# A change to a kernel

A Trainium2 kernel in raw Bass. Each change is traced through the code before it is run; then its result is given, and at the end why.

## The inputs

From the reference program:

~~~python
kernel_name = 'mk_macaron_d2_jaxref_r8_8a33c1'
~~~

The reference program's inputs, by name, type and shape:

~~~text
L0_attn_x: float32 [4, 512, 128]
L0_attn_in_proj_w: float32 [512, 128]
L0_attn_conv_w: float32 [256, 1, 4]
L0_attn_conv_b: float32 [256]
L0_attn_x_proj_w: float32 [33, 256]
L0_attn_dt_proj_w: float32 [256, 1]
L0_attn_dt_proj_b: float32 [256]
L0_attn_A_log: float32 [256, 16]
L0_attn_D: float32 [256]
L0_attn_out_proj_w: float32 [128, 256]
L0_ffn_w1_w: float32 [512, 128]
L0_ffn_w1_s: float32 [512]
L0_ffn_w2_w: float32 [512, 128]
L0_ffn_w2_s: float32 [512]
L0_ffn_h1_w: float32 [512, 512]
L0_ffn_h1_s: float32 [512]
L0_ffn_h2_w: float32 [512, 512]
L0_ffn_h2_s: float32 [512]
L0_ffn_w3_w: float32 [128, 512]
L0_ffn_w3_s: float32 [128]
L1_attn_Wq: float32 [128, 1024]
L1_attn_bq: float32 [1024]
L1_attn_Wkv: float32 [128, 256]
L1_attn_bkv: float32 [256]
L1_attn_Wo: float32 [1024, 128]
L1_ffn_gate_w: float32 [64, 128]
L1_ffn_gate_bias: float32 [64]
L1_ffn_Wg: float32 [64, 88, 128]
L1_ffn_Wu: float32 [64, 88, 128]
L1_ffn_Wd: float32 [64, 128, 88]
L1_ffn_Sg: float32 [176, 128]
L1_ffn_Su: float32 [176, 128]
L1_ffn_Sd: float32 [128, 176]
~~~

## The kernel

This version passes the check below. Parts that the changes do not touch are left out, as marked.

~~~python
from contextlib import ExitStack
import numpy as np
import concourse.bass as bass
from concourse import mybir
P = 128
T = 512
NB = 4
NT = T * NB
HID = 512
HC = HID // P
DS = 16
MC = 2
HEADS = 8
E, I = 64, 88
NG = 8
CH = E * I // P
PAIRS = CH // 2
NTT = NT // P
EPS = 1e-5
MASKED = 1e30
GONE = -3e38
F32 = mybir.dt.float32
F32R = mybir.dt.float32r
# ... lines 24 to 29 stand in the diff
NCOL = 75
R_GB, R_BV, NROW = 0, 64, 192
K_ID, K_MASK, K_PE, K_TIE, K_ID64, K_ID32, NCONST = 0, 128, 256, 768, 832, 896, 928
W_G, W_U, W_H1, W_H2, W_3, NW = 0, 512, 1024, 3072, 5120, 5632
M_IN, M_X, M_OUT, NM = 0, 512, 578, 834
A_Q, A_K, A_V, A_O, NA = 0, 1024, 1152, 1280, 2304
S_R, S_G, S_U, NS = 0, 64, 240, 416
def program(nc, d):
    ctx = ExitStack()
    with ctx:
        def keeper(stack):
            return lambda name, shape, dt=F32: stack.enter_context(nc.sbuf_tensor(name, shape, dt))
        def sem(name):
            return ctx.enter_context(nc.semaphore(name))
        sb = keeper(ctx)
        x = sb("x", [P, NT])
        with ExitStack() as s:
            m_h = keeper(s)("m_h", [P, 4, T])
            m_hc = keeper(s)("m_hc", [P, 4, T])
        xn_hi = sb("xn_hi", [P, NT], F32R)
        xn_lo = sb("xn_lo", [P, NT], F32R)
        ln_c = sb("ln_c", [P, NT])
        ln_t = sb("ln_t", [P, NT])
        cols = sb("cols", [P, NCOL])
        rows = sb("rows", [P, NROW])
        const = sb("const", [P, NCONST])
        mean_w = sb("mean_w", [P, P])
        rstd = sb("rstd", [P, NTT])
        unused = sb("unused", [P, 24])
        w3_half = sb("w3_half", [P, 1])
        neg_a = sb("neg_a", [P, MC * DS])
        with ExitStack() as layer:
            lb = keeper(layer)
            wh, wl = lb("wh", [P, NW], F32R), lb("wl", [P, NW], F32R)
            with ExitStack() as s:
                fb = keeper(s)
                w_raw = fb("w_raw", [P, NW])
                f_s = fb("f_s", [P, HC, T])
                f_h = fb("f_h", [P, HC, T])
                hid_hi = fb("hid_hi", [P, 3, HC, T], F32R)
                hid_lo = fb("hid_lo", [P, 3, HC, T], F32R)
            with ExitStack() as s:
                fb = keeper(s)
                m_raw = fb("m_raw", [P, 2 * T])
                dt_b = m_raw[:, :].rearrange("p (m t) -> p m t", m=MC)
# ... lines 75 to 82 stand in the diff
                du = fb("du", [P, MC, NT])
# ... lines 84 to 90 stand in the diff
            ah, al = lb("ah", [P, NA], F32R), lb("al", [P, NA], F32R)
            sh, sl = lb("sh", [P, NS], F32R), lb("sl", [P, NS], F32R)
            sd_h, sd_l = lb("sd_h", [I, 2, P], F32R), lb("sd_l", [I, 2, P], F32R)
            with ExitStack() as s:
                fb = keeper(s)
                a_raw = fb("a_raw", [P, NA])
                e_raw = fb("e_raw", [P, 2, 4, P])
                eh, el = fb("eh", [P, 2, 4, P], F32R), fb("el", [P, 2, 3, P], F32R)
                rwt = fb("rwt", [P, NT], F32R)
                s_raw = fb("s_raw", [P, NS])
                sd_raw = fb("sd_raw", [I, 2, P])
                r_s = fb("r_s", [P, NTT, E])
                r_c = fb("r_c", [P, NTT, E])
                r_t = fb("r_t", [P, NTT * E])
                r_u = fb("r_u", [P, NTT * E])
                r_small = fb("r_small", [P, 4, NTT * NG])
                rw_cat = fb("rw_cat", [P, NTT, 2, E])
                e_s = fb("e_s", [P, 4, T])
                e_p = fb("e_p", [P, 2, T])
                e_h = fb("e_h", [P, 4, T])
                e_hi = fb("e_hi", [P, 4, T], F32R)
                e_lo = fb("e_lo", [P, 4, T], F32R)
# ... lines 113 to 127 left out
        ps = ctx.enter_context(nc.psum_tensor("ps", [P, 8, T], F32))
        ident = const[:, K_ID:K_ID + P]
# ... lines 130 to 138 left out
        a_in, a_hi, a_lo = sem("a_in"), sem("a_hi"), sem("a_lo")
        class Signals:
            def __init__(self, sems, base):
                self.sems, self.base = sems, base
            def __getitem__(self, name):
                return self.sems[name]
            def __call__(self, name, n):
                return self.sems[name], self.base[name] + n
        def group(tag, counts, runs):
            sems = {n: sem(f"{tag}_{n}") for n in counts}
            primed.extend(sems.values())
            return [Signals(sems, {n: 1 + k * c for n, c in counts.items()}) for k in range(runs)]
        primed, primed_all = [], sem("primed_all")
        TILES = 2 * NB + CH * NB
        ROUTE_STEPS = 25
        LN = group("ln", dict.fromkeys("mean centred squared var dev inv diag spread normed xn_hi xn_lo".split(), NB), 6)
        F1, F2 = group("ffn", {"gate": 4 * NB, "up": 4 * NB, "silu": 4 * NB, "hidden": 4 * NB, "mid": 8 * NB, "gelu": 8 * NB,
                               "hid_hi": 12 * NB, "hid_lo": 12 * NB, "out": NB, "x_new": NB}, 2)
        E1, E2 = group("moe", {"raw_in0": 32 * PAIRS, "raw_in1": 32 * PAIRS, "small_in": 32, "small_hi": 2, "small_lo": 2,
                               "logits": 2, "scores": 2, "route": ROUTE_STEPS, "routed": 2, "rw_t": 4, "rwt": 4,
                               "spread": CH * NB, "w_hi": 2 * CH, "w_lo": 2 * CH, "x_new": NB}
# ... lines 160 to 167 stand in the diff
        block = ctx.enter_context(nc.Block())
        def end_phase(eng):
            eng.drain().then_inc(phase_end, 1)
        def start_phase(eng, k):
            eng.wait_ge(phase_end, 4 * k)
        def cut(b):
            return slice(b * T, (b + 1) * T)
        def mm3(pe, out, w_hi, w_lo, x_hi, x_lo, start, stop):
            pe.matmul(out, w_hi, x_hi, start=start, stop=False, skip_group_check=True)
            pe.matmul(out, w_hi, x_lo, start=False, stop=False, skip_group_check=True)
            return pe.matmul(out, w_lo, x_hi, start=False, stop=stop, skip_group_check=True)
        def split_hi(act, hi, full):
            return act.activation(hi, full, ACT.Identity)
        def split_lo(eng, lo, full, hi):
            return eng.tensor_tensor(lo, full, hi.bitcast(F32), ALU.subtract)
        loads = []
        def load_table(act, function):
            act.activation(unused[:, len(loads):len(loads) + 1], cols[:, C_EPS:C_EPS + 1], function)
            loads.append(function)
        def ln_pe(pe, L, between=lambda b: None):
            def mean(b):
# ... lines 189 to 215 left out
        def ln_dve(dve, L, between=lambda step: None):
# ... lines 217 to 219 left out
            def diagonal(b):
# ... lines 221 to 224 left out
                dve.scalar_tensor_tensor(ln_t[:, cut(b)].rearrange("p (t n) -> p t n", t=4), ident.unsqueeze(1).broadcast_to([P, 4, P]),
                                         float(P), r.unsqueeze(2).broadcast_to([P, 4, P]), ALU.mult, ALU.mult).then_inc(L["diag"], 1)
            def normalise(b):
                dve.wait_ge(*L("spread", b + 1))
                dve.tensor_tensor(ln_c[:, cut(b)], ln_c[:, cut(b)], ps[:, 4 + b, :], ALU.mult).then_inc(L["normed"], 1)
# ... lines 230 to 275 left out
        def one_mean(pe, L, blk, bank=MEAN_BANK):
            pe.matmul(ps[:, bank, :], mean_w[:, :], x[:, blk], start=True, stop=True).then_inc(L["mean"], 1)
        def one_var(pe, L, b, bank=VAR_BANK):
# ... lines 279 to 282 left out
        def one_spread(pe, L, b, bank=SPREAD_BANK):
            pe.wait_ge(*L("diag", b + 1))
            pe.matmul(ps[:, bank, :], mean_w[:, :], one_t, start=True, stop=True).then_inc(L["spread"], 1)
        def one_centre(dve, L, b, blk, bank=MEAN_BANK):
# ... lines 287 to 289 left out
        def one_diagonal(dve, L, b):
# ... lines 291 to 293 left out
            dve.scalar_tensor_tensor(one_t.rearrange("p (t n) -> p t n", t=4), ident.unsqueeze(1).broadcast_to([P, 4, P]),
                                     float(P), one_r.unsqueeze(2).broadcast_to([P, 4, P]), ALU.mult, ALU.mult).then_inc(L["diag"], 1)
        def one_normalise(dve, L, b, bank=SPREAD_BANK):
            dve.wait_ge(*L("spread", b + 1))
            dve.tensor_tensor(one_c, one_c, ps[:, bank, :], ALU.mult).then_inc(L["normed"], 1)
# ... lines 299 to 301 left out
        def one_deviation(act, L, b, bank=VAR_BANK):
# ... lines 303 to 320 left out
        def ffn_blocks(eng, block_):
            block_(0, cut(0), None, cut(1))
            with eng.Fori(1, NB - 1) as i:
                block_(i, bass.ds(i * T, T), bass.ds((i - 1) * T, T), bass.ds((i + 1) * T, T))
            block_(NB - 1, cut(NB - 1), cut(NB - 2), None)
        def ffn_pe(pe, S, L, N):
# ... lines 327 to 337 left out
            def block_(i, blk, before, following):
                for o in range(HC):
                    u = slice(W_U + o * P, W_U + (o + 1) * P)
                    if before is not None and o == 3:
                        pe.wait_ge(*S("x_new", i))
# ... lines 343 to 366 left out
                for k in range(HC):
# ... lines 368 to 370 left out
                    if following is not None and k < HC - 1:
                        if k == 0:
                            pe.wait_ge(*L("xn_lo", i + 2))
                        gate(following, k)
# ... lines 375 to 380 left out
        def ffn_act(act, S, N):
            def block_(i, blk, before, following):
# ... lines 383 to 398 left out
        def ffn_dve(dve, S, N):
            def split(i, layer_, o):
                q = 4 * layer_ + o
                dve.tensor_copy(hid_hi[:, layer_, o, :], f_h[:, o, :]).then_inc(S["hid_hi"], 1)
                dve.wait_ge(*S("hid_hi", 12 * i + q + 1))
                split_lo(dve, hid_lo[:, layer_, o, :], f_h[:, o, :], hid_hi[:, layer_, o, :]).then_inc(S["hid_lo"], 1)
            def block_(i, blk, before, following):
                for o in range(HC):
                    dve.wait_ge(*S("up", 4 * i + o + 1))
                    dve.wait_ge(*S("silu", 4 * i + o + 1))
                    dve.scalar_tensor_tensor(f_h[:, o, :], ps[:, 4 + o, :], cols[:, C_W2 + o:C_W2 + o + 1], f_s[:, o, :],
                                             ALU.mult, ALU.mult).then_inc(S["hidden"], 1)
                    dve.wait_ge(*S("hidden", 4 * i + o + 1))
                    split(i, 0, o)
                    if before is not None and o == 0:
                        one_centre(dve, N, i - 1, before)
                if before is not None:
                    one_diagonal(dve, N, i - 1)
                    one_normalise(dve, N, i - 1)
                for layer_ in (1, 2):
                    for o in range(HC):
                        dve.wait_ge(*S("gelu", 8 * i + 4 * (layer_ - 1) + o + 1))
                        split(i, layer_, o)
                dve.wait_ge(*S("out", i + 1))
                dve.scalar_tensor_tensor(x[:, blk], ps[:, 3, :], w3_half[:, :], x[:, blk], ALU.mult, ALU.add).then_inc(S["x_new"], 1)
            ffn_blocks(dve, block_)
        def ffn_pool(pool, N):
            with pool.Fori(0, NB - 1) as i:
# ... lines 427 to 433 stand in the diff
        def scan_blocks(eng, item, finish):
            for q in range(HEAD):
                item(0, cut(0), q, False)
            with eng.Fori(0, NB - 1) as i:
                blk, following = bass.ds(i * T, T), bass.ds((i + 1) * T, T)
                for q in range(HEAD, ITEMS):
                    item(i, blk, q, False)
                for q in range(HEAD):
                    item(i + 1, following, q, False)
                    finish(i, blk, q)
            for q in range(HEAD, ITEMS):
                item(NB - 1, cut(NB - 1), q, True)
            for q in range(HEAD):
                finish(NB - 1, cut(NB - 1), q)
        def mix_pe(pe, L):
            def in_proj(i, blk):
                after(pe, "conv", 6 * i)
                after(pe, "sz", 2 * i)
                for o in range(2 * MC):
                    w = slice(M_IN + o * P, M_IN + (o + 1) * P)
                    mm3(pe, ps[:, o, :], mh[:, w], ml[:, w], xn_hi[:, blk], xn_lo[:, blk], True, True)\
                        .then_inc(M["inproj"] if o < MC else M["zproj"], 1)
            def x_proj(i):
                for m in range(MC):
# ... lines 458 to 463 stand in the diff
                    last = mm3(pe, ps[:, 5, :], dtw_hi[:, m, :], dtw_lo[:, m, :], g_hi[:, m, :], g_lo[:, m, :], m == 0, m == MC - 1)
                last.then_inc(M["bcdt"], 1)
            one_mean(pe, L, cut(LAST))
            pe.wait_ge(*M("w_lo", 1))
            in_proj(0, cut(0))
            one_var(pe, L, LAST)
            one_spread(pe, L, LAST)
            pe.wait_ge(*M("dt_w", 2))
            pe.wait_ge(*L("xn_lo", NB))
            with pe.Fori(0, NB - 1) as i:
                in_proj(i + 1, bass.ds((i + 1) * T, T))
                x_proj(i)
            x_proj(NB - 1)
# ... lines 477 to 485 stand in the diff
                if q + SPREAD_AHEAD < ITEMS:
# ... lines 487 to 496 stand in the diff
                pe.matmul(ps[:, 4 + m, :], ident, m_hc[:, q % DEEP, :], start=(n == 0), stop=(n == DS - 1),
                          skip_group_check=True).then_inc(M["y_sum"], 1)
            def finish(i, blk, q):
                if q == 4:
                    after(pe, "x_new", i)
                    for m in range(MC):
                        pe.wait_ge(*M("g_lo", 2 * i + m + 1))
                        w = slice(M_OUT + m * P, M_OUT + (m + 1) * P)
                        last = mm3(pe, ps[:, 6, :], mh[:, w], ml[:, w], g_hi[:, m, :], g_lo[:, m, :], m == 0, m == MC - 1)
                    last.then_inc(M["out"], 1)
            pe.wait_ge(*M("sel_set", 1))
            pe.wait_ge(*M("bc_zero", 1))
# ... lines 509 to 518 stand in the diff
                for m in range(MC):
                    act.wait_ge(*M("inproj", 2 * i + m + 1))
                    after(act, "xc", 2 * (i - 1) + m + 1)
                    act.activation(m_y[:, m, :], ps[:, m, :], ACT.Identity, scale=cols[:, C_CONV + 4 * m + 3:C_CONV + 4 * m + 4],
                                   bias=cols[:, C_CB + m:C_CB + m + 1]).then_inc(M["biased"], 1)
            def silus(i, blk, out, name, source, done, count):
                for m in range(MC):
# ... lines 526 to 535 stand in the diff
                                   bias=cols[:, C_DTB + m:C_DTB + m + 1]).then_inc(M["v"], 1)
            load_table(act, ACT.Silu)
# ... lines 538 to 550 stand in the diff
                act.activation(du[:, :, cut(b)], du[:, :, cut(b)], ACT.Exp).then_inc(M["e"], 1)
            for b in range(NB):
                act.wait_ge(*M("e", b + 1))
                act.activation(du[:, :, cut(b)], du[:, :, cut(b)], ACT.Ln, bias=1.0).then_inc(M["ln"], 1)
            act.wait_ge(*M("aexp", 2))
            def item(i, blk, q, last):
                n, m = q // MC, q % MC
                if q == 0:
                    act.wait_ge(*M("dt_b", i + 1))
# ... lines 560 to 569 stand in the diff
                    for m in range(MC):
                        act.wait_ge(*M("gated", 2 * i + m + 1))
                        split_hi(act, g_hi[:, m, :], m_y[:, m, :]).then_inc(M["g_hi"], 1)
            scan_blocks(act, item, finish)
        def mix_dve(dve):
            dve.wait_ge(*M("w_lo", 1))
            for half, (src, dst) in enumerate(((mh, dtw_hi), (ml, dtw_lo))):
                v = src[:, M_X:M_X + 66].rearrange("p (m c) -> p m c", m=MC)[:, :, 0:1].bitcast(F32)
                dve.tensor_copy(dst[:, :, :], v.broadcast_to([P, MC, P])).then_inc(M["dt_w"], 1)
            def conv(i):
                for m in range(MC):
                    dve.wait_ge(*M("biased", 2 * i + m + 1))
                    for s_, j in enumerate((2, 1, 0)):
                        back = 3 - j
                        after(dve, "conv", 6 * i + 3 * m + s_)
                        dve.scalar_tensor_tensor(m_y[:, m, back:T], ps[:, m, 0:T - back], cols[:, C_CONV + 4 * m + j:C_CONV + 4 * m + j + 1],
                                                 m_y[:, m, back:T], ALU.mult, ALU.add).then_inc(M["conv"], 1)
            def split(i, blk):
                for m in range(MC):
                    dve.wait_ge(*M("xc", 2 * i + m + 1))
                    after(dve, "bcdt", i)
                    dve.tensor_copy(g_hi[:, m, :], xc[:, m, blk]).then_inc(M["xc_hi"], 1)
# ... lines 592 to 598 stand in the diff
            conv(0)
            with dve.Fori(0, NB - 1) as i:
                blk = bass.ds(i * T, T)
                split(i, blk)
                conv(i + 1)
                after_proj(i, blk)
            split(NB - 1, cut(NB - 1))
            after_proj(NB - 1, cut(NB - 1))
            dve.wait_ge(*M("aexp", 1))
            dve.tensor_scalar(neg_a[:, :], neg_a[:, :], -1.0, None, ALU.mult).then_inc(M["aexp"], 1)
            def dt_copy(i, blk):
                dve.tensor_copy(dt_b, dt[:, :, blk]).then_inc(M["dt_b"], 1)
            def softplus_end(b):
                dve.wait_ge(*M("ln", b + 1))
                dve.scalar_tensor_tensor(dt[:, :, cut(b)], dt[:, :, cut(b)], 0.0, du[:, :, cut(b)], ALU.max, ALU.add).then_inc(M["dt"], 1)
            def dt_times_xc(b):
                dve.wait_ge(*M("dt", b + 1))
                dve.tensor_tensor(du[:, :, cut(b)], dt[:, :, cut(b)], xc[:, :, cut(b)], ALU.mult).then_inc(M["du"], 1)
            softplus_end(0)
            dve.wait_ge(*M("dt", 1))
            dt_copy(0, cut(0))
            dt_times_xc(0)
            def input_term(i, blk, q):
                n, m = q // MC, q % MC
                bank = ps[:, B_BANKS[q % DEEP], :]
                dve.wait_ge(*M("b_spread", 32 * i + q + 1))
                dve.tensor_tensor(bank, du[:, m, blk], bank, ALU.mult).then_inc(M["db"], 1)
            def item(i, blk, q, last):
                following = bass.ds((i + 1) * T, T)
                if q == ITEMS - 2 and not last:
                    dve.wait_ge(*M("da", 32 * i + ITEMS))
                    dt_copy(i + 1, following)
                if q + 1 < ITEMS:
                    input_term(i, blk, q + 1)
                elif not last:
                    input_term(i + 1, following, 0)
                dve.wait_ge(*M("da", 32 * i + q + 1))
                dve.wait_ge(*M("db", 32 * i + q + 1))
                after(dve, "hc", 32 * i + q + 1 - DEEP)
                dve.tensor_tensor_scan(m_h[:, q % DEEP, :], m_da[:, q % DEEP, :], ps[:, B_BANKS[q % DEEP], :], 0.0,
                                       ALU.mult, ALU.add).then_inc(M["h"], 1)
                if isinstance(i, int) and i == 0 and q < HEAD:
# ... lines 641 to 643 left out
                        dt_times_xc(q // 2 + 1)
                    if q == HEAD - 1:
                        dve.wait_ge(*M("du", NB))
            def finish(i, blk, q):
                if q == 1:
                    for m in range(MC):
                        dve.wait_ge(*M("y_sum", 32 * i + 31 + m))
                        dve.scalar_tensor_tensor(m_y[:, m, :], xc[:, m, blk], cols[:, C_D + m:C_D + m + 1], ps[:, 4 + m, :],
                                                 ALU.mult, ALU.add).then_inc(M["ylin"], 1)
                if q == 2:
                    for m in range(MC):
                        dve.wait_ge(*M("ylin", 2 * i + m + 1))
                        dve.tensor_tensor(m_y[:, m, :], m_y[:, m, :], sz[:, m, blk], ALU.mult).then_inc(M["gated"], 1)
                if q == 4:
                    for m in range(MC):
                        dve.wait_ge(*M("g_hi", 2 * i + m + 1))
                        split_lo(dve, g_lo[:, m, :], m_y[:, m, :], g_hi[:, m, :]).then_inc(M["g_lo"], 1)
                if q == 7:
                    dve.wait_ge(*M("out", i + 1))
                    dve.tensor_tensor(x[:, blk], x[:, blk], ps[:, 6, :], ALU.add).then_inc(M["x_new"], 1)
            dve.wait_ge(*M("du", 1))
# ... lines 665 to 680 stand in the diff
        def moe_pe(pe, S, L, last_block):
            def logits(b):
                if S is E1 and b == 0:
                    pe.wait_ge(*S("small_lo", 1))
                if not last_block and b == 0:
                    pe.wait_ge(*L("centred", NB))
                pe.wait_ge(*L("xn_lo", b + 1))
                for t in range(4 * b, 4 * b + 4):
                    tt = slice(t * P, (t + 1) * P)
                    r = slice(S_R, S_R + E)
                    out = ps[:, t // 8, (t % 8) * E:(t % 8 + 1) * E]
                    pe.matmul(out, xn_hi[:, tt], sh[:, r], start=True, stop=False, skip_group_check=True)
                    pe.matmul(out, xn_hi[:, tt], sl[:, r], start=False, stop=False, skip_group_check=True)
                    last = pe.matmul(out, xn_lo[:, tt], sh[:, r], start=False, stop=True, skip_group_check=True)
                if b % 2 == 1:
                    last.then_inc(S["logits"], 1)
            if last_block:
                one_mean(pe, L, cut(LAST))
                logits(0)
                one_var(pe, L, LAST)
                logits(1)
# ... lines 702 to 709 left out
            def gate_up(t, gh, gl, uh, ul, b, rows_):
                pe.wait_ge(*S("silu", t))
                mm3(pe, ps[0:rows_, 4, :], gh, gl, xn_hi[:, cut(b)], xn_lo[:, cut(b)], True, True).then_inc(S["gate"], 1)
                pe.wait_ge(*S("gated", t))
# ... lines 714 to 762 left out
            with pe.Fori(0, PAIRS - 1) as i:
# ... lines 764 to 770 left out
        def moe_act(act, S):
            act.wait_ge(*S("small_in", 32))
            act.activation(sh[:, :], s_raw[:, :], ACT.Identity).then_inc(S["small_hi"], 1)
            act.activation(sd_h[:, :, :], sd_raw[:, :, :], ACT.Identity).then_inc(S["small_hi"], 1)
        def moe_act_tiles(act, S, attention):
# ... lines 776 to 780 left out
            def gate_up_high(i, c, read):
                act.wait_ge(*S(f"raw_in{c}", 32 * i + 32))
                act.wait_ge(*S("spread", read))
                act.activation(eh[:, c, 1:4, :], e_raw[:, c, 1:4, :], ACT.Identity).then_inc(S["w_hi"], 1)
            def down_high(i, c, read):
                act.wait_ge(*S("down", read))
                act.activation(eh[:, c, 0, :], e_raw[:, c, 0, :], ACT.Identity).then_inc(S["w_hi"], 1)
            def silu(t, buf, rows_):
                act.wait_ge(*S("gate", t + 1))
                if not (isinstance(t, int) and t < 4):
                    act.wait_ge(*S("gated", t - 3))
                act.activation(e_s[0:rows_, buf, :], ps[0:rows_, 4, :], ACT.Silu).then_inc(S["silu"], 1)
            def high(t, buf, rows_):
                act.wait_ge(*S("gated" if rows_ == I else "weighted", t + 1))
# ... lines 795 to 808 left out
            for g in range(4):
                act.wait_ge(*S("rw_t", g + 1))
                act.activation(rwt[:, cut(g)], ps[:, 6 + g % 2, :], ACT.Identity).then_inc(S["rwt"], 1)
# ... lines 812 to 825 left out
            with act.Fori(0, PAIRS - 1) as i:
# ... lines 827 to 833 left out
        def moe_pool_tiles(pool, S, attention):
# ... lines 835 to 861 left out
            with pool.Fori(0, PAIRS - 1) as i:
                pair(i, False)
            pair(PAIRS - 1, True)
        def moe_dve(dve, S):
            def shared_gate(t):
# ... lines 867 to 870 left out
                dve.tensor_tensor(e_h[0:I, t % 4, :], e_s[0:I, t % 4, :], ps[0:I, 5, :], ALU.mult).then_inc(S["gated"], 1)
# ... lines 872 to 887 left out
            bias = rows[:, R_GB:R_GB + E].unsqueeze(1).broadcast_to([P, NTT, E])
# ... lines 889 to 901 left out
            one = [s_.unsqueeze(2) for s_ in small]
# ... lines 903 to 908 left out
            other = g3.unsqueeze(2).broadcast_to([P, NTT, NG, NG])
            own = g3.unsqueeze(3).broadcast_to([P, NTT, NG, NG])
            t4 = r_t[:, :].rearrange("p (t g k) -> p t g k", g=NG, k=NG)
            tie = const[:, K_TIE:K_TIE + E].unsqueeze(1).broadcast_to([P, NTT, E])
# ... lines 913 to 915 left out
            step(dve.scalar_tensor_tensor(u3, t3, 0.0, tie, ALU.is_equal, ALU.mult))
# ... lines 917 to 919 left out
            step(dve.tensor_tensor(c8, c8, small[1].unsqueeze(2).broadcast_to([P, NGT, 8]), ALU.mult))
# ... lines 921 to 928 left out
            step(dve.scalar_tensor_tensor(u3, t3, GONE, r_s[:, :, :], ALU.is_equal, ALU.mult))
# ... lines 930 to 933 left out
            step(dve.scalar_tensor_tensor(t3, u3, 2.5, total.unsqueeze(2).broadcast_to([P, NTT, E]), ALU.mult, ALU.mult))
# ... lines 935 to 938 left out
            def gate(t, buf, rows_):
# ... lines 940 to 942 left out
                dve.tensor_tensor(e_p[0:rows_, buf % 2, :], e_s[0:rows_, buf, :], ps[0:rows_, 5, :], ALU.mult).then_inc(S["gated"], 1)
                dve.wait_ge(*S("gated", t + 1))
                dve.wait_ge(*S("h_lo", t - 3))
            with dve.Fori(0, PAIRS) as i:
                for j in range(PER):
# ... lines 948 to 950 left out
                    dve.tensor_tensor(e_h[:, j % 4, :], e_p[:, j % 2, :], ps[:, 6 + j % 2, :], ALU.mult).then_inc(S["weighted"], 1)
            for b in range(NB):
                dve.wait_ge(*S("down", SHARED + PER * (PAIRS - 1) + NB + b + 1))
                dve.scalar_tensor_tensor(x[:, cut(b)], ps[:, b, :], 0.5, x[:, cut(b)], ALU.mult, ALU.add).then_inc(S["x_new"], 1)
        def moe_load_small(sp, S):
            sp.dma_start(s_raw[:, :], d["l1_small"]).then_inc(S["small_in"], 16)
            sp.dma_start(sd_raw[:, :, :], d["sd"]).then_inc(S["small_in"], 16)
        def moe_load(sp, S):
            def chunk(i, c):
                sp.dma_start(e_raw[:, c, 0:3, :], d["experts"][bass.ds(2 * i + c, 1)].rearrange("a p k n -> p (a k) n"))\
                    .then_inc(S[f"raw_in{c}"], 16)
                sp.dma_start(e_raw[:, c, 3, :], d["pick"][bass.ds(2 * i + c, 1)].rearrange("a p n -> p (a n)"))\
# ... lines 963 to 965 left out
            with sp.Fori(0, PAIRS - 1) as i:
                for c in range(2):
                    sp.wait_ge(*S("w_lo", 4 * i + 2 * c + 2))
# ... lines 969 to 985 left out
        def att_pe(pe, L):
# ... lines 987 to 1052 left out
            def out_proj(i, h):
                pe.wait_ge(*A("o_lo", 8 * i + h + 1))
                if h == 0:
                    pe.wait_ge(*A("x_new", i))
# ... lines 1057 to 1059 left out
            def heads(i, last):
                blk, following = bass.ds(i * T, T), bass.ds((i + 1) * T, T)
                for h in range(HEADS):
# ... lines 1063 to 1067 left out
                    elif h == HEADS - 2 and not last:
                        k_proj(i + 1, following)
                    elif not last:
                        q_proj(i + 1, following, 0)
# ... lines 1072 to 1078 left out
                if not last:
                    q_proj(i + 1, following, 1)
# ... lines 1081 to 1098 left out
            with pe.Fori(0, NB - 1) as i:
                heads(i, False)
            heads(NB - 1, True)
        def att_act(act):
# ... lines 1103 to 1106 left out
            def v_high(i):
                act.wait_ge(*A("v32", i + 1))
                act.wait_ge(*A("o", 8 * i))
                act.activation(v_hi[:, :, :].rearrange("p t n -> p (t n)"), kv32[:, 1, :], ACT.Identity).then_inc(A["v_hi"], 1)
# ... lines 1111 to 1123 left out
            def output(i, h):
# ... lines 1125 to 1127 left out
                act.activation(o32[:, :], ps[:, 6, :], ACT.Identity).then_inc(A["o32"], 1)
# ... lines 1129 to 1131 left out
            def heads(i, last):
                for h in range(HEADS):
# ... lines 1134 to 1136 left out
                    for unit, (_, part, n, _) in enumerate(PT_UNITS):
                        act.wait_ge(*A("pt", 3 * (8 * i + h) + unit + 1))
                        act.wait_ge(*A("o", 8 * i + h))
                        act.activation(pt_hi[:, part, 0:n], pt_psum(unit), ACT.Identity).then_inc(A["pt_hi"], 1)
                    if h < HEADS - 2:
                        q_high(i, h + 2)
                    elif h == HEADS - 1 and not last:
# ... lines 1144 to 1155 left out
            with act.Fori(0, NB - 1) as i:
                heads(i, False)
            heads(NB - 1, True)
        def att_dve(dve, L):
            dve.tensor_copy(idr[:, :], ident).then_inc(A["mask"], 1)
            dve.tensor_copy(maskr[:, :], const[:, K_MASK:K_MASK + P]).then_inc(A["mask"], 1)
            pe_t = const[:, K_PE:K_PE + T]
            dve.tensor_scalar(k_add[:, :], pe_t, cols[:, C_BK:C_BK + 1], -SCALE, ALU.add, ALU.mult).then_inc(A["k_add"], 1)
            dve.wait_ge(*A("k_add", 1))
            def k_full(i):
                dve.wait_ge(*A("kp", i + 1))
                dve.wait_ge(*A("k_lo", i))
                dve.scalar_tensor_tensor(kv32[:, 0, :], ps[:, 5, :], -SCALE, k_add[:, :], ALU.mult, ALU.add).then_inc(A["k32"], 1)
            def v_full(i):
                dve.wait_ge(*A("vp", i + 1))
                dve.wait_ge(*A("v_lo", i))
                dve.tensor_tensor(kv32[:, 1, :].rearrange("p (t n) -> p t n", t=4), ps[:, 0, :].rearrange("p (t n) -> p t n", t=4),
                                  rows[:, R_BV:R_BV + P].unsqueeze(1).broadcast_to([P, 4, P]), ALU.add).then_inc(A["v32"], 1)
# ... lines 1174 to 1184 left out
            def normalise(i, h):
                g = 8 * i + h
                for half, tiles in enumerate(((3, 2), (0, 1))):
# ... lines 1188 to 1191 left out
                    for r in tiles:
                        n = P * (r + 1)
                        dve.tensor_scalar(p32[:, r, 0:n], p32[:, r, 0:n], st[:, h % 2, 2, r:r + 1], None, ALU.mult).then_inc(A["pn"], 1)
            def heads(i, last):
                blk = bass.ds(i * T, T) if not last else cut(i)
                for h in range(HEADS):
# ... lines 1198 to 1200 left out
                    elif h == HEADS - 2 and not last:
                        k_full(i + 1)
                    elif not last:
# ... lines 1204 to 1214 left out
                dve.tensor_tensor(x[:, blk], x[:, blk], ps[:, 7, :], ALU.add).then_inc(A["x_new"], 1)
# ... lines 1216 to 1220 left out
            with dve.Fori(0, NB - 1) as i:
                heads(i, False)
            heads(NB - 1, True)
        def att_pool(pool):
# ... lines 1225 to 1237 left out
            def heads(i, last):
                for h in range(HEADS):
# ... lines 1240 to 1243 left out
                    elif h == HEADS - 1 and not last:
                        k_low(i + 1)
                        q_low(i + 1, 0)
                    if h == 1 and not last:
                        pool.wait_ge(*A("vp", i + 1))
                        pool.tensor_copy(xb_hi[:, :], xn_hi[:, bass.ds((i + 1) * T, T)].bitcast(F32)).then_inc(A["xb_hi"], 1)
                    if h == 3 and not last:
                        pool.tensor_copy(xb_lo[:, :], xn_lo[:, bass.ds((i + 1) * T, T)].bitcast(F32)).then_inc(A["xb_lo"], 1)
                o_low(i, HEADS - 1)
                if not last:
                    v_low(i + 1)
                    q_low(i + 1, 1)
            k_low(0)
            q_low(0, 0)
            v_low(0)
            q_low(0, 1)
            with pool.Fori(0, NB - 1) as i:
                heads(i, False)
            heads(NB - 1, True)
        FFN_CUTS = (W_G, W_H1, W_H2, NW)
        @block.sync
        def _(sp):
            sp.dma_start(x[:, 0:T], d["x"][:, 0:T]).then_inc(loaded, 16)
            sp.dma_start(cols[:, :], d["cols"]).then_inc(loaded, 16)
            sp.dma_start(const[:, 0:P], d["const"][:, 0:P]).then_inc(loaded, 16)
            sp.dma_start(x[:, T:NT], d["x"][:, T:NT]).then_inc(loaded, 16)
            for k in range(3):
                w = slice(FFN_CUTS[k], FFN_CUTS[k + 1])
                sp.dma_start(w_raw[:, w], d["ffn"][:, w]).then_inc(ffn_in[k], 16)
            sp.dma_start(const[:, P:NCONST], d["const"][:, P:NCONST]).then_inc(loaded_late, 16)
            sp.dma_start(rows[:, :], d["rows"]).then_inc(loaded_late, 16)
# ... lines 1275 to 1280 stand in the diff
            sp.dma_start(a_raw[:, :], d["attn"]).then_inc(a_in, 16)
            moe_load(sp, E1)
            start_phase(sp, 5)
            moe_load(sp, E2)
            for b in range(NB):
                sp.wait_ge(*E2("x_new", b + 1))
                sp.dma_start(d["out"][:, cut(b)], x[:, cut(b)]).then_inc(stored, 16)
            sp.wait_ge(stored, 16 * NB)
        @block.tensor
        def _(pe):
            pe.wait_ge(primed_all, 1)
            pe.wait_ge(ones_set, 1)
            pe.wait_ge(loaded, 64)
            ffn_pe(pe, F1, LN[0], LN[1])
            end_phase(pe)
            start_phase(pe, 1)
            mix_pe(pe, LN[1])
            end_phase(pe)
            start_phase(pe, 2)
            ffn_pe(pe, F2, LN[2], LN[3])
            end_phase(pe)
# ... lines 1302 to 1350 left out
        def _(dve):
# ... lines 1352 to 1354 left out
            dve.tensor_scalar(w3_half[:, :], cols[:, C_W3:C_W3 + 1], 0.5, None, ALU.mult).then_inc(ones_set, 1)
# ... lines 1356 to 1382 left out
            start_phase(dve, 4)
            ln_dve(dve, LN[4])
            att_dve(dve, LN[4])
            end_phase(dve)
            start_phase(dve, 5)
            ln_dve(dve, LN[5])
            moe_dve(dve, E2)
            end_phase(dve)
        @block.gpsimd
        def _(pool):
            for signal in primed:
                pool.sem_inc(signal, 1)
            pool.sem_inc(primed_all, 1)
            ln_pool(pool, LN[0])
            pool.wait_ge(w_hi_c, 1)
            split_lo(pool, wl[:, W_H2:NW], w_raw[:, W_H2:NW], wh[:, W_H2:NW]).then_inc(w_split_c, 1)
            pool.wait_ge(*M("raw_in", 16))
            pool.tensor_copy(mh[:, :], m_raw[:, 0:NM]).then_inc(M["w_hi"], 1)
            pool.wait_ge(*M("w_hi", 1))
            split_lo(pool, ml[:, :], m_raw[:, 0:NM], mh[:, :]).then_inc(M["w_lo"], 1)
            ffn_pool(pool, LN[1])
            end_phase(pool)
            start_phase(pool, 1)
            pool.wait_ge(loaded_late, 32)
            pool.memset(bc[4 * DS:P, :].bitcast(F32), 0.0).then_inc(M["bc_zero"], 1)
            pool.wait_ge(*M("bc_zero", 1))
            one_low(pool, LN[1], LAST, cut(LAST))
            mix_pool(pool)
            end_phase(pool)
            start_phase(pool, 2)
            ln_pool(pool, LN[2])
            ffn_pool(pool, LN[3])
            end_phase(pool)
            start_phase(pool, 3)
            moe_pool(pool, E1)
            one_low(pool, LN[3], LAST, cut(LAST))
            moe_pool_tiles(pool, E1, True)
            end_phase(pool)
            start_phase(pool, 4)
            ln_pool(pool, LN[4])
            att_pool(pool)
            end_phase(pool)
            start_phase(pool, 5)
            ln_pool(pool, LN[5])
            moe_pool_tiles(pool, E2, False)
            end_phase(pool)
def constants():
    k = np.zeros((P, NCONST), np.float32)
    p = np.arange(P)
    k[:, K_ID:K_ID + P] = np.eye(P)
# ... lines 1433 to 1439 left out
    k[:2 * 2 * DS, K_ID32:K_ID32 + 2 * DS] = p[:2 * 2 * DS, None] % 32 == np.arange(2 * DS)[None, :]
# ... lines 1441 to 1443 left out
def kernel(**a):
# ... lines 1445 to 1451 left out
        return v.reshape(-1, P).T
    arrays = {
        "x": a[m + "x"].reshape(NT, P).T,
        "ffn": np.concatenate([a[f + "w1_w"].T, a[f + "w2_w"].T, chunks(a[f + "h1_w"].T), chunks(a[f + "h2_w"].T),
                               chunks(a[f + "w3_w"].T)], axis=1),
        "mixer": np.concatenate([a[m + "in_proj_w"].T, chunks(a[m + "x_proj_w"].T), chunks(a[m + "out_proj_w"].T)], axis=1),
        "attn": np.concatenate([a[t + "Wq"], a[t + "Wkv"], chunks(a[t + "Wo"])], axis=1),
        "l1_small": np.concatenate([a[r + "gate_w"].T, a[r + "Sg"].T, a[r + "Su"].T], axis=1),
        "sd": a[r + "Sd"].T.reshape(2, I, P).transpose(1, 0, 2),
        "experts": np.stack([a[r + "Wd"].transpose(0, 2, 1).reshape(CH, P, P),
                             a[r + "Wg"].reshape(CH, P, P).transpose(0, 2, 1),
                             a[r + "Wu"].reshape(CH, P, P).transpose(0, 2, 1)], axis=2),
        "cols": np.concatenate(
            [column(a[f + n]) for n in ("w1_s", "w2_s", "h1_s", "h2_s", "w3_s")]
            + [a[m + "conv_w"].reshape(MC, P, 4).transpose(1, 0, 2).reshape(P, -1), column(a[m + "conv_b"]),
               column(a[m + "dt_proj_w"].reshape(-1)), column(a[m + "dt_proj_b"]), column(a[m + "D"]),
               a[m + "A_log"].reshape(MC, P, DS).transpose(1, 0, 2).reshape(P, -1),
               column(a[t + "bq"]), column(a[t + "bkv"][:P]), np.zeros((P, 1), np.float32)], axis=1),
        "rows": np.concatenate([np.broadcast_to(a[r + "gate_bias"], (P, E)), np.broadcast_to(a[t + "bkv"][P:], (P, P))], axis=1),
    }
    arrays["const"], arrays["pick"] = constants()
# ... lines 1473 to 1478 stand in the diff
    return np.ascontiguousarray(got.T).reshape(NB, T, P)
~~~

## The check

Each version is built for the chip and then run in the instruction-level simulator with its race detector on. The run must end, and the outputs must be finite and agree with the reference within bounds. A version can fail by a data race, a semaphore race, a deadlock, NaN or inf, wrong values, a read of memory that it has not written, or a refusal by the build. The simulator fills memory that was never written with NaN and refuses most reads of bytes that still belong to an earlier tile.

## Change 1, to the kernel above

~~~diff
--- before.py
+++ after.py
@@ -24,6 +24,7 @@
 ACT = mybir.ActivationFunctionType
 ALU = mybir.AluOpType
 AX = mybir.AxisListType.X
+C_RING = 4
 C_W1, C_W2, C_H1, C_H2, C_W3 = 0, 4, 8, 12, 16
 C_CONV, C_CB, C_DTW, C_DTB, C_D = 17, 25, 27, 29, 31
 C_ALOG, C_BQ, C_BK, C_EPS = 33, 65, 73, 74
@@ -75,8 +76,9 @@
                 mh, ml = fb("mh", [P, NM], F32R), fb("ml", [P, NM], F32R)
                 dtw_hi = fb("dtw_hi", [P, MC, P], F32R)
                 dtw_lo = fb("dtw_lo", [P, MC, P], F32R)
-                sel_bc = fb("sel_bc", [P, 2 * DS, P], F32R)
+                sel_bc = fb("sel_bc", [P, DS, P], F32R)
                 bc = fb("bc", [P, NT], F32R)
+                bc_f = fb("bc_f", [2 * DS, 2, T])
                 xc = fb("xc", [P, MC, NT])
                 sz = fb("sz", [P, MC, NT])
                 dt = fb("dt", [P, MC, NT])
@@ -84,7 +86,7 @@
                 g_hi = fb("g_hi", [P, MC, T], F32R)
                 g_lo = fb("g_lo", [P, MC, T], F32R)
                 m_y = fb("m_y", [P, MC, T])
-                m_c = fb("m_c", [P, 2, T])
+                m_c = fb("m_c", [P, C_RING, T])
                 m_da = ln_t[:, :].rearrange("p (k t) -> p k t", k=4)
         with ExitStack() as layer:
             lb = keeper(layer)
@@ -160,8 +162,8 @@
                        | dict.fromkeys("gate up silu gated weighted h_hi h_lo down".split(), TILES), 2)
         M, = group("mix", dict.fromkeys((
             "raw_in w_hi w_lo dt_w sel_set inproj zproj biased conv xc sz xc_hi xc_lo bcdt "
-            "bc_hi bc_lo v nabs e ln dt du b_spread c_spread da db h c_copy hc y_sum ylin "
-            "gated g_hi g_lo out x_new aexp bc_zero dt_b").split(), 0), 1)
+            "bc_hi bc_lo bc_full v nabs e ln dt du b_spread da db h hc y_sum ylin "
+            "gated g_hi g_lo out x_new aexp bc_zero dt_b c_out0 c_out1 c_in0 c_in1 c_in2 c_in3").split(), 0), 1)
         A, = group("att", dict.fromkeys((
             "mask k_add xb_hi xb_lo kp vp k32 k_hi k_lo v32 v_hi v_lo qp q32 q_hi q_lo s "
             "min p inv pn pt pt_hi pt_lo o o32 o_hi o_lo y x_new").split(), 0), 1)
@@ -427,7 +429,7 @@
                 one_low(pool, N, i, bass.ds(i * T, T))
         ITEMS, HEAD = DS * MC, 8
         DEEP = 4
-        B_BANKS, C_BANK, SPREAD_AHEAD = (0, 1, 3, 7), 2, 3
+        B_BANKS, SPREAD_AHEAD = (0, 1, 3, 7), 3
         def after(eng, name, n):
             if not isinstance(n, int) or n > 0:
                 eng.wait_ge(*M(name, n))
@@ -458,6 +460,7 @@
                     pe.wait_ge(*M("xc_lo", 2 * i + m + 1))
                     if m == 0:
                         after(pe, "bc_lo", i)
+                        after(pe, "bc_full", i)
                         after(pe, "v", 2 * i)
                     w = slice(M_X + 33 * m + 1, M_X + 33 * m + 33)
                     mm3(pe, ps[0:2 * DS, 4, :], mh[:, w], ml[:, w], g_hi[:, m, :], g_lo[:, m, :], m == 0, m == MC - 1)
@@ -477,9 +480,6 @@
             def spread_b(i, blk, q):
                 after(pe, "h", 32 * i + q + 1 - DEEP)
                 pe.matmul(ps[:, B_BANKS[q % DEEP], :], sel_bc[:, q // MC, :], bc[:, blk], start=True, stop=True).then_inc(M["b_spread"], 1)
-            def spread_c(i, blk, n):
-                after(pe, "c_copy", 16 * i + n)
-                pe.matmul(ps[:, C_BANK, :], sel_bc[:, DS + n, :], bc[:, blk], start=True, stop=True).then_inc(M["c_spread"], 1)
             def item(i, blk, q, last):
                 n, m = q // MC, q % MC
                 following = bass.ds((i + 1) * T, T)
@@ -487,10 +487,6 @@
                     spread_b(i, blk, q + SPREAD_AHEAD)
                 elif not last:
                     spread_b(i + 1, following, q + SPREAD_AHEAD - ITEMS)
-                if m == 0 and n + 1 < DS:
-                    spread_c(i, blk, n + 1)
-                elif m == 0 and not last:
-                    spread_c(i + 1, following, 0)
                 if n == 0:
                     after(pe, "ylin", 2 * i + m - 1)
                 pe.wait_ge(*M("hc", 32 * i + q + 1))
@@ -509,10 +505,10 @@
             pe.wait_ge(*M("conv", 6 * NB))
             pe.wait_ge(*M("sz", 2 * NB))
             pe.wait_ge(*M("bc_lo", NB))
+            pe.wait_ge(*M("bc_full", NB))
             pe.wait_ge(*M("v", 2 * NB))
             for q in range(SPREAD_AHEAD):
                 spread_b(0, cut(0), q)
-            spread_c(0, cut(0), 0)
             scan_blocks(pe, item, finish)
         def mix_act(act):
             def before_conv(i):
@@ -526,10 +522,12 @@
                     act.wait_ge(*M(done, count * (i * MC + m + 1)))
                     act.wait_ge(phase_end, 4)
                     act.activation(out[:, m, blk], source[:, m, :], ACT.Silu).then_inc(M[name], 1)
-            def after_proj(i, blk):
+            def after_proj(i, blk, slot):
                 act.wait_ge(*M("bcdt", i + 1))
                 act.wait_ge(phase_end, 4)
                 act.activation(bc[0:2 * DS, blk], ps[0:2 * DS, 4, :], ACT.Identity).then_inc(M["bc_hi"], 1)
+                after(act, f"c_out{i % 2}", 16 * (i // 2))
+                act.activation(bc_f[:, slot, :], ps[0:2 * DS, 4, :], ACT.Identity).then_inc(M["bc_full"], 1)
                 for m in range(MC):
                     act.wait_ge(phase_end, 4)
                     act.activation(dt[:, m, blk], ps[:, 5, :], ACT.Identity, scale=cols[:, C_DTW + m:C_DTW + m + 1],
@@ -538,13 +536,13 @@
             before_conv(0)
             silus(0, cut(0), sz, "sz", ps[:, MC:2 * MC, :], "zproj", 1)
             silus(0, cut(0), xc, "xc", m_y, "conv", 3)
-            with act.Fori(0, NB - 1) as i:
-                blk, following = bass.ds(i * T, T), bass.ds((i + 1) * T, T)
+            for i in range(NB - 1):
+                blk, following = cut(i), cut(i + 1)
                 before_conv(i + 1)
                 silus(i + 1, following, sz, "sz", ps[:, MC:2 * MC, :], "zproj", 1)
-                after_proj(i, blk)
+                after_proj(i, blk, i % 2)
                 silus(i + 1, following, xc, "xc", m_y, "conv", 3)
-            after_proj(NB - 1, cut(NB - 1))
+            after_proj(NB - 1, cut(NB - 1), 1)
             act.activation(neg_a[:, :], cols[:, C_ALOG:C_ALOG + MC * DS], ACT.Exp).then_inc(M["aexp"], 1)
             for b in range(NB):
                 act.wait_ge(*M("nabs", b + 1))
@@ -560,10 +558,6 @@
                 after(act, "h", 32 * i + q + 1 - DEEP)
                 act.activation(m_da[:, q % DEEP, :], dt_b[:, m, :], ACT.Exp,
                                scale=neg_a[:, m * DS + n:m * DS + n + 1]).then_inc(M["da"], 1)
-                if m == 1:
-                    act.wait_ge(*M("c_spread", 16 * i + n + 1))
-                    after(act, "hc", 32 * i + 2 * n - 2)
-                    act.activation(m_c[:, n % 2, :], ps[:, C_BANK, :], ACT.Identity).then_inc(M["c_copy"], 1)
             def finish(i, blk, q):
                 if q == 3:
                     after(act, "out", i)
@@ -592,7 +586,7 @@
                     dve.wait_ge(*M("xc_hi", 2 * i + m + 1))
                     split_lo(dve, g_lo[:, m, :], xc[:, m, blk], g_hi[:, m, :]).then_inc(M["xc_lo"], 1)
             def after_proj(i, blk):
-                dve.wait_ge(*M("bc_hi", i + 1))
+                dve.wait_ge(*M("bc_full", i + 1))
                 split_lo(dve, bc[2 * DS:4 * DS, blk], ps[0:2 * DS, 4, :], bc[0:2 * DS, blk]).then_inc(M["bc_lo"], 1)
                 dve.wait_ge(*M("v", 2 * i + 2))
                 dve.scalar_tensor_tensor(du[:, :, blk], dt[:, :, blk], -1.0, dt[:, :, blk], ALU.mult, ALU.min).then_inc(M["nabs"], 1)
@@ -665,16 +659,27 @@
             input_term(0, cut(0), 0)
             scan_blocks(dve, item, finish)
         def mix_pool(pool):
-            pool.tensor_copy(sel_bc[:, :, :], const[:, K_ID32:K_ID32 + 2 * DS].unsqueeze(2).broadcast_to([P, 2 * DS, P]))\
+            pool.tensor_copy(sel_bc[:, :, :], const[:, K_ID32:K_ID32 + DS].unsqueeze(2).broadcast_to([P, DS, P]))\
                 .then_inc(M["sel_set"], 1)
             def item(i, blk, q, last):
                 n = q // MC
                 pool.wait_ge(*M("h", 32 * i + q + 1))
                 if q % MC == 0:
-                    pool.wait_ge(*M("c_copy", 16 * i + n + 1))
+                    pool.wait_ge(*M(f"c_in{n % C_RING}", 16 * (DS // C_RING * i + n // C_RING + 1)))
                 after(pool, "y_sum", 32 * i + q + 1 - DEEP)
-                pool.tensor_tensor(m_hc[:, q % DEEP, :], m_h[:, q % DEEP, :], m_c[:, n % 2, :], ALU.mult).then_inc(M["hc"], 1)
+                pool.tensor_tensor(m_hc[:, q % DEEP, :], m_h[:, q % DEEP, :], m_c[:, n % C_RING, :], ALU.mult).then_inc(M["hc"], 1)
             scan_blocks(pool, item, lambda i, blk, q: None)
+        def mix_load_c(sp):
+            c_rows = d["c_rows"]
+            for b in range(NB):
+                sp.wait_ge(*M("bc_full", b + 1))
+                sp.dma_start(c_rows[:, cut(b)], bc_f[DS:2 * DS, b % 2, :]).then_inc(M[f"c_out{b % 2}"], 16)
+            for b in range(NB):
+                sp.wait_ge(*M(f"c_out{b % 2}", 16 * (b // 2 + 1)))
+                for n in range(DS):
+                    if DS * b + n >= C_RING:
+                        sp.wait_ge(*M("hc", MC * (DS * b + n + 1 - C_RING)))
+                    sp.dma_start(m_c[:, n % C_RING, :], c_rows[n:n + 1, cut(b)].broadcast_to([P, T])).then_inc(M[f"c_in{n % C_RING}"], 16)
         SHARED = 2 * NB
         PER = 2 * NB
         AHEAD = 3
@@ -1275,6 +1280,7 @@
             sp.wait_ge(primed_all, 1)
             sp.wait_ge(w_split, 4)
             sp.dma_start(m_raw[:, 0:NM], d["mixer"]).then_inc(M["raw_in"], 16)
+            mix_load_c(sp)
             start_phase(sp, 2)
             moe_load_small(sp, E1)
             start_phase(sp, 3)
@@ -1473,6 +1479,7 @@
     arrays = {f"in_{k}": np.ascontiguousarray(v) for k, v in arrays.items()}
     nc = bacc.Bacc("TRN2", target_bir_lowering=False, num_devices=1)
     d = {k[3:]: nc.dram_tensor(k, v.shape, F32, kind="ExternalInput").ap() for k, v in arrays.items()}
+    d["c_rows"] = nc.dram_tensor("c_rows", (DS, NT), F32).ap()
     d["out"] = nc.dram_tensor("out", (P, NT), F32, kind="ExternalOutput").ap()
     program(nc, d)
     got = run_bass_kernel_spmd(nc, [arrays], core_ids=[0]).results[0]["out"]
~~~

### Trace

1. The hunks, in order.
 - `C_RING = 4` is added.
 - `sel_bc` shrinks from 32 to 16 selectors, and `bc_f [32, 2, T]` is new.
 - `m_c` grows from 2 to 4 slots.
 - Group M loses `c_spread` and `c_copy`. It gains `bc_full`, `c_out0/1` and `c_in0..3`.
 - `C_BANK` (bank 2) goes.
 - `x_proj` also waits for `bc_full` before bank 4 is rewritten.
 - `spread_c` and its calls go. PE waits for `bc_full` NB before the scan.
 - ACT `after_proj` gains a second read of bank 4 into `bc_f`, and its loop becomes a Python loop.
 - ACT `item` loses the C copy.
 - DVE `after_proj` waits for `bc_full` in place of `bc_hi`.
 - Pool builds 16 selectors, waits for `c_in*` and reads `m_c[n % 4]`.
 - `mix_load_c` on SP stores C rows to DRAM `c_rows` and loads them back broadcast.
 - SP calls it before `start_phase(sp, 2)`, and `c_rows` is declared.

2. Space. `sel_bc` gives back 16·128·4 = 8192 bytes. `bc_f` takes 2·512·4 = 4096 and `m_c` takes 2·512·4 = 4096. The net is 0, so the end of the stack is where it was. Semaphores: M goes from 39 to 44 names. With LN 11, ffn 10, moe 23 and att 30 the groups hold 118, leaving ample room for the loose ones.

3. Several buffers shift by up to 8192 bytes. Is a shifted one written while phase 0 still uses the overlaid FFN memory? `m_raw`, `mh`, `ml` and `dtw_*` precede `sel_bc`, so the early writes keep their addresses. `sel_bc` and the `bc` memset come after Pool's `start_phase(pool, 1)`. `xc`, `sz`, `dt` and `bc` on ACT follow `act.wait_ge(phase_end, 4)`. The new `bc_f` activation has no such wait directly before it, but the `bc_hi` activation two lines up does, and waits execute in program order. `m_y` follows `inproj`, which PE produces after its own phase start. `m_c` is first written after `bc_full`. All are behind the phase end.

4. Values. Bank 4 rows 0..15 are B and 16..31 are C: the old selector for C was `DS + n`. The store takes `bc_f[DS:2 * DS, b % 2, :]`, 16 rows, into `c_rows[:, cut(b)]`, so `c_rows[n]` is C row n. For B, selector n has ones at p = n and n+32 (`p % 32 == n`, p < 64), the hi and lo rows. `sel_bc[:, q // MC, :]` indexes 0..15 at most, inside 16. C is now plain fp32, at least as exact as hi plus lo.

5. The `bc_f` slots. ACT: i=0 slot 0 with count 0, so `after` skips; i=1 slot 1, skipped; i=2 slot 0 waits `c_out0` ≥ 1+16; i=3 slot 1 waits `c_out1` ≥ 17. SP sends b=0 after `bc_full` ≥ 2, b=1 after 3, b=2 after 4, b=3 after 5. Can increments of b=2 stand in for b=0 on `c_out0`? The DMA page warns about two transfers in flight on one semaphore. The b=2 DMA is issued only after `bc_full` 3, which ACT raises only after seeing `c_out0` ≥ 17. Only one is in flight.

6. DRAM round trip. Loads for b wait `c_out{b%2}` ≥ 1 + 16·(b//2+1): 17, 17, 33, 33. That is the full count of the store of `cut(b)`, so the completion semaphore orders write before read, as the Trainium skill's DMA page requires. `c_rows` has no unwritten bytes when read. The source `[1, T]` broadcast to 128 rows repeats only the source, which is permitted; the dtype is F32 on both sides, so SP needs no cast.

7. The `m_c` ring. b=0, n=0..3 go at once. n=4 waits `hc` ≥ 1+2·(4+1−4) = 3: both products of n=0 are done. b=1, n=0: linear 16, waits `hc` 2·13 = 26, the products of linear 12, which used slot 0. Last: linear 63 waits 2·60 = 120, covering linear 59 in slot 3. Pool for (i, n) waits `c_in{n%4}` ≥ 1+16·(4i + n//4 + 1): i=0 n=0 gives 17; n=4 gives 33; i=1 n=0 gives 81, the fifth load of slot 0; i=3 n=15 gives 257, its sixteenth. Counts match. Since Pool saw load k before `hc` let load k+1 go, one transfer per semaphore is in flight. The q=1 product needs no new wait, having followed q=0 on Pool.

8. Could this cycle? SP needs `hc` only of items four n back; those need `h`, `y_sum` and already issued loads. SP first waits for all four `bc_full`, and ACT's waits there need only stores for b=0 and 1, issued as soon as `bc_full` 1 and 2 arrive. Nothing in the projection stage waits for `c_in`. SP has no other phase 1 load to serve, since the next line is `start_phase(sp, 2)`. No cycle.

9. Bank 4 with two ACT reads. DVE reads bank 4 after `bc_full`, so the ACT reads are over. PE rewrites it in `x_proj(i)` after `bc_lo` i and `bc_full` i; for i=0 in the Fori the wait is ≥ 1, met by priming. The scan's `y_sum` use of bank 4 comes after `bc_full` NB. Bank 2 has no scan user any more, and its earlier `zproj` reads are closed by `sz`.

10. DVE dropped `bc_hi`, yet `split_lo` reads `bc[0:2 * DS, blk]` that the `bc_hi` activation wrote. Is that write covered? `bc_full` sits on the next ACT instruction of the same queue. The PSUM page calls the ScalarE queue strict FIFO and says attached increments fire on completion. Strict FIFO execution puts the earlier, equally long write ahead of the later completion, though the pages state completion order outright only for matmuls. The known hazard on one engine is a following instruction reading too early, and here the reader is another engine behind the later completion. This is not firmly closed by a line, but the reading favours order.

11. Removed waits. `c_copy` guarded bank 2 and the two-slot `m_c` only; both uses are gone. ACT's `hc` wait protected `m_c` and moved to SP. `da`, `db`, `h` and `y_sum` guards are untouched. The unrolled ACT loop passes ints: `before_conv(1)` waits `xc` on 2·0+m+1, as before, and `cut` gives the same blocks.

12. Priming and the phase end. `c_out*` and `c_in*` are raised by 1 before `primed_all`, which SP waits for, as with `raw_in`. Every `c_in` load finishes before the Pool product that waits for it, hence before Pool's `end_phase`, so no DMA outlives phase 1.

13. Weighing. Slots, counts, values, space and bank guards agree. The riskiest new access is the DMA overwrite of `m_c[:, n % C_RING, :]`, closed by `sp.wait_ge(*M("hc", MC * (DS * b + n + 1 - C_RING)))`. The remaining doubt is the `bc_hi` write covered only through `bc_full`; if the detector refused it, a data race would come first. The forecast is a pass.

Verdict before the run: it passes the check (chance of passing: 82 in 100).

### Result

The version passed the check. It also gave the right result on a Trainium2 chip.

## Why change 1 passed

A near version failed with a data race:

~~~text
PsumBankConflict: PSUM bank conflict (core 0): DVE READ(ps) and the earlier Activation READ(ps) both use PSUM bank 4, partitions 0-31, and nothing orders them: the earlier instruction is Activation instruction #97 and engine DVE is only synchronized with Activation instructions through #96.
Prior Instruction I-4380 : ACT Activation out=[dt.float32@bc_f_set:[[1024, 32], [1, 512]]] in=[dt.float32@ps_set+2048:[[4096, 32], [1, 512]], 0, 1, 0] func=ActivationFunctionType.Identity  update:S[mix_bc_full]++1
[cut]
~~~

From that version to this one (the hunks that bear on the fault; 4 others are left out):

~~~diff
--- before.py
+++ after.py
@@ -526,5 +527,5 @@
                 act.wait_ge(phase_end, 4)
                 act.activation(bc[0:2 * DS, blk], ps[0:2 * DS, 4, :], ACT.Identity).then_inc(M["bc_hi"], 1)
-                after(act, "c_out", 16 * (i - 1))
+                after(act, f"c_out{i % 2}", 16 * (i // 2))
                 act.activation(bc_f[:, slot, :], ps[0:2 * DS, 4, :], ACT.Identity).then_inc(M["bc_full"], 1)
                 for m in range(MC):
@@ -586,5 +587,5 @@
                     split_lo(dve, g_lo[:, m, :], xc[:, m, blk], g_hi[:, m, :]).then_inc(M["xc_lo"], 1)
             def after_proj(i, blk):
-                dve.wait_ge(*M("bc_hi", i + 1))
+                dve.wait_ge(*M("bc_full", i + 1))
                 split_lo(dve, bc[2 * DS:4 * DS, blk], ps[0:2 * DS, 4, :], bc[0:2 * DS, blk]).then_inc(M["bc_lo"], 1)
                 dve.wait_ge(*M("v", 2 * i + 2))
@@ -673,7 +674,7 @@
             for b in range(NB):
                 sp.wait_ge(*M("bc_full", b + 1))
-                sp.dma_start(c_rows[:, cut(b)], bc_f[DS:2 * DS, b % 2, :]).then_inc(M["c_out"], 16)
+                sp.dma_start(c_rows[:, cut(b)], bc_f[DS:2 * DS, b % 2, :]).then_inc(M[f"c_out{b % 2}"], 16)
             for b in range(NB):
-                sp.wait_ge(*M("c_out", 16 * (b + 1)))
+                sp.wait_ge(*M(f"c_out{b % 2}", 16 * (b // 2 + 1)))
                 for n in range(DS):
                     if DS * b + n >= C_RING:
~~~

The easiest break is PSUM bank 4 in the projection stage. ACT now reads `ps[0:2 * DS, 4, :]` twice, first into `bc` (`bc_hi`), then into `bc_f` (`bc_full`). DVE's `split_lo` reads the same bank and partitions 0-31.

The rule is on the PSUM skill page and in the message: two engines must not use one bank and quadrant unordered, even for two reads. `dve.wait_ge(*M("bc_full", i + 1))` keeps it. It waits for the later ACT read, and the earlier `bc_hi` write is covered by ACT's order.

The near version waited for `bc_hi`. Its message names Activation #97, which updates `mix_bc_full`, while DVE was synchronized only through #96. That leaves the second read unordered with DVE's read, and waiting for `bc_full` removes exactly this gap.

The near version also put all stores on one `c_out`, so two stores in flight could fill each other's count, which the DMA page warns of. The message does not show that fault. Here `c_out0` and `c_out1` each have one store in flight: the store for b=2 follows the third `bc_full`, which ACT raises only after `c_out0` reaches 17.

The `m_c` ring is held by SP's `hc` wait and Pool's per-slot `c_in` waits.

The trace in hindsight. Step 9 decided it: DVE reads bank 4 only after `bc_full`, so both ACT reads are over. It gave this one short sentence and named no conflict between readers, although the near version failed there. The recounts hold: 8192 bytes freed against 4096 + 4096, 44 names in M and 118 in the groups, `c_out` waits 17, 17, 33, 33, and slot 3's sixteenth load at 257.

Step 10 left open whether `bc_full` covers the `bc_hi` write. The detector accepts it, and its wording "synchronized with Activation instructions through #96" shows that it counts ACT instructions in order. The chip run gave the right result but does not prove the ordering. Step 2's ample room for the loose semaphores rests partly on left-out lines, since not all of their definitions are printed; the build accepted the count.

To carry over. When an engine gains a second read of a PSUM bank, check that every other engine's later access to that bank and quadrant, reads included, waits for the last of these reads and not for the one whose data it needs.
